# A change to a kernel

A Trainium2 kernel in raw Bass. Each change is traced through the code before it is run; then its result is given, and at the end why.

## The inputs

The reference program's inputs, by name, type and shape:

~~~text
x: float32 [4, 256, 256]
ctx_2048: float32 [4, 256, 256]
L0_ffn_router_weight: float32 [16, 256]
L0_ffn_router_bias: float32 [16]
L0_ffn_gate_up_proj: float32 [16, 256, 512]
L0_ffn_gate_up_proj_bias: float32 [16, 512]
L0_ffn_down_proj: float32 [16, 256, 256]
L0_ffn_down_proj_bias: float32 [16, 256]
~~~

## The kernel

This version passes the check below. Parts that the changes do not touch are left out, as marked.

~~~python
import math
from contextlib import ExitStack
import concourse.bass as bass
from concourse import mybir
F32 = mybir.dt.float32
F32R = mybir.dt.float32r
BF16 = mybir.dt.bfloat16
F16 = mybir.dt.float16
U32 = mybir.dt.uint32
I32 = mybir.dt.int32
ALU = mybir.AluOpType
ACT = mybir.ActivationFunctionType
AX = mybir.AxisListType
P = 128
# ... lines 15 to 18 left out
TOP_K = 4
WARM_UP = 36
def xattn_moe(nc, x, ctx_in, w_router, b_router, w_gu, b_gu, w_dn, b_dn, score_dram, out):
    B, S, D = x.shape
    E = w_router.shape[0]
    H = 16
    HD = D // H
    PAIRS = H // 2
    T = B * S
    NT = T // P
    TB = S // P
    KD = D // P
    F = w_dn.shape[1]
# ... lines 32 to 36 left out
    NB = T * TOP_K // P + E - 1
    NB_PAD = NB + NB % 2
    XG = 6
    LAST = 2
    NS = NB - LAST
    ST_RING, P_RING, O_RING = 4, 12, 4
    HALF = T * TOP_K // 2
    assert (B, TB, KD, FD, E, P * 8) == (4, 2, 2, 2, 16, T)
    y_dram = nc.dram_tensor("y_rows", (T, D + E), F32, kind="Internal").ap()
    pair_dram = nc.dram_tensor("pair_rows", (2 * HALF + 1 + P * NB_PAD, D), F32, kind="Internal").ap()
    with ExitStack() as es:
        def sb(name, shape, dt=F32):
            return es.enter_context(nc.sbuf_tensor(name, shape, dt))
        def sem(name):
            return es.enter_context(nc.semaphore(name))
        ps = es.enter_context(nc.psum_tensor("ps", [P, 8, 512], F32))
        SCORE, WORK, PVB = (0, 1, 2, 3), (4, 5, 6), 7
        ident = sb("ident", [P, P])
        ident_b = sb("ident_b", [P, P], BF16)
# ... lines 56 to 65 left out
        before_b = sb("before_b", [P, P], BF16)
        ones_b = sb("ones_b", [P, P], BF16)
        pair_v = sb("pair_v", [P, NT * TOP_K])
        pair_k = sb("pair_k", [P, NT * TOP_K])
        iota_h = sb("iota_h", [P, P], F16)
        zeros = sb("zeros", [P, D])
        b_down = sb("b_down", [P, D])
# ... lines 73 to 78 left out
        x_tok = sb("x_tok", [P, NT, D])
        ctx_tok = sb("ctx_tok", [P, NT, D])
        y_ext = sb("y_ext", [P, NT, D + E])
# ... lines 82 to 89 left out
        q_norm = sb("q_norm", [P, 2, TB, D])
        v_aug = sb("v_aug", [P, 2, TB, H, 32])
        neg_max = sb("neg_max", [P, 2, TB, 2, 2, 4])
# ... lines 93 to 100 stand in the diff
        wr_t = sb("wr_t", [P, KD, E])
        wr_mean = sb("wr_mean", [P, 1])
        neg_mr = sb("neg_mr", [P, TB])
# ... lines 104 to 106 left out
        idx_f = sb("idx_f", [P, NT, TOP_K])
# ... lines 108 to 120 left out
        vblk_g = sb("vblk_g", [P, NT * TOP_K])
        low_hot = stacks[:, 4 * W:4 * W + NT * TOP_K * P // 2].bitcast(F16).rearrange("p (j n) -> p j n", n=P)
        vblk_hot = sb("vblk_hot", [P, NT * TOP_K, P], F16)
        low_dist = mask_diag.rearrange("p a n -> p (a n)").bitcast(F16).rearrange("p (a n) -> p a n", n=P)
        live_b = sb("live_b", [P, 1], BF16)
        live_f = sb("live_f", [P, 1])
        pick = sb("pick", [P, NB_PAD], F32R)
        slots_t = sb("slots_t", [P, P], F32R)
# ... lines 129 to 135 stand in the diff
        xg = ctx_tok.rearrange("p t d -> p (t d)")[:, 0:XG * (D + E)].rearrange("p (r n) -> p r n", r=XG)
        v_flat = v_aug.rearrange("p a t h c -> p (a t h c)")
        gate = v_flat[:, 0:2 * F].rearrange("p (r f) -> p r f", r=2)
# ... lines 139 to 147 left out
        planes = w_all[:, 0:6, :].rearrange("p e n -> p (e n)")[:, 0:NT * TOP_K * D].rearrange("p (t k d) -> p t k d", t=NT, k=TOP_K)
# ... lines 149 to 161 left out
        w_mid = sem("w_mid")
# ... lines 163 to 167 left out
        dve_step = sem("dve_step")
# ... lines 169 to 185 left out
        o_evac = sem("o_evac")
        y_ready = sem("y_ready")
# ... lines 188 to 190 left out
        tables_ready = sem("tables_ready")
        zero_rows = sem("zero_rows")
# ... lines 193 to 202 stand in the diff
        mask_rep_ready = sem("mask_rep_ready")
        score_ready = sem("score_ready")
# ... lines 205 to 209 left out
        vblk_hot_ready = sem("vblk_hot_ready")
        low_ready = sem("low_ready")
        dist_ready = sem("dist_ready")
        act_hot_ready = sem("act_hot_ready")
        low_hot_ready = sem("low_hot_ready")
        late_high_ready = sem("late_high_ready")
# ... lines 216 to 220 left out
        slot_full = sem("slot_full")
        slot_tok_ready = sem("slot_tok_ready")
        block_e_full = sem("block_e_full")
        block_e_ready = sem("block_e_ready")
# ... lines 225 to 227 left out
        xt_ready = sem("xt_ready")
        gu_done = sem("gu_done")
        g_ready = sem("g_ready")
        u_ready = sem("u_ready")
# ... lines 232 to 278 left out
        PARTS = [(0, NT // 2), (NT // 2, NT - TB), (NT - TB, NT)]
# ... lines 280 to 292 left out
        slot_of = {u: i for i, u in enumerate(uses)}
        def by_act(n):
            return t_use(n)[2] == 1 or n == 0
        emptied = []
# ... lines 297 to 309 left out
        bank_of, before = [], []
        last_use = {}
        free, preamble = WORK + SCORE, None
        for u in steps + late:
# ... lines 314 to 317 left out
            if u in slot_of:
                bank = min(free, key=lambda k: last_use.get(k, -1))
# ... lines 320 to 336 left out
        def queries_out(eng, b, n):
            t, half, _ = t_use(n)
            u = ("T", b, n)
            eng.wait_ge(work_full, slot_of[u] + 1)
            if b >= 2:
                eng.wait_ge(st_full, 2 * UNITS * (b - 1))
            dst = q_t[:, b % 2, 4 * half:4 * half + 4, t * P:(t + 1) * P]
            src = ps[:, work_bank(u), :].rearrange("p (a q) -> p a q", a=4)
            if by_act(n):
# ... lines 346 to 353 stand in the diff
        block = es.enter_context(nc.Block())
        @block.sync
        def _(sp):
            def load_weights(e, done):
                sp.dma_start(w_all[:, e, 0:KD * 2 * F].rearrange("p (k n) -> p k n", k=KD),
                             w_gu[e].rearrange("(k p) n -> p k n", p=P)).then_inc(done, 16)
                sp.dma_start(w_all[:, e, KD * 2 * F:W].rearrange("p (k n) -> p k n", k=FD),
                             w_dn[e].rearrange("(k p) n -> p k n", p=P)).then_inc(done, 16)
            for b in range(B):
                sp.dma_start(x_tok[:, TB * b:TB * b + TB, :], x[b].rearrange("(t p) d -> p t d", p=P)
                             ).then_inc(x_in[b], 16)
                if b >= 1:
                    sp.dma_start(ctx_tok[:, TB * b:TB * b + TB, :], ctx_in[b].rearrange("(t p) d -> p t d", p=P)
# ... lines 367 to 373 stand in the diff
                for half in range(2):
                    sp.wait_ge(*emptied[slot_of[("M", b, half)]])
                    for s in range(2):
                        sp.dma_start(q_t[64 * s + 32:64 * s + 33, b % 2, 4 * half:4 * half + 4, :].bitcast(F32),
                                     max_t[4 * s:4 * s + 4, b % 2, half, :].bitcast(F32)
                                     ).then_inc(max_rows[b % 2][half], 16)
                    if 2 * b + half < 4:
                        e = 2 + 2 * b + half
                        if e == 4:
                            sp.wait_ge(small_t, 1)
                        load_weights(e, w_early)
                    if b >= 2:
                        sp.wait_ge(zero_rows, 1)
                        at = (b - 2) * (HALF + 1) + half * HALF // 2
# ... lines 388 to 390 left out
            sp.wait_ge(work_full, slot_of[("T", B - 1, 7)] + 1)
            for half in range(2):
                sp.wait_ge(max_rows[1][half], 64)
            for e in range(10, 14):
                load_weights(e, w_late)
            def biases(par):
                sp.wait_ge(st_full, 2 * UNITS * (B - 1 + par))
                sp.dma_start(bias_all[:, par * E // 2:(par + 1) * E // 2, :],
                             b_gu[par * E // 2:(par + 1) * E // 2, :].partition_broadcast(P)).then_inc(bias_in[par], 16)
            def y_rows(part):
                lo, hi = PARTS[part]
                sp.wait_ge(y_ready, hi)
                sp.wait_ge(score_ready, part + 1)
                sp.dma_start(y_dram[lo * P:hi * P, :].rearrange("(t p) d -> p t d", p=P),
                             y_ext[:, lo:hi, :]).then_inc(y_out, 16)
            biases(0)
# ... lines 407 to 416 stand in the diff
                load_weights(e, w_last)
            sp.wait_ge(xt_full, NB)
            for r in range(O_RING):
# ... lines 420 to 426 stand in the diff
                sp.dma_start(out[j].rearrange("(t p) d -> p t d", p=P), x_tok[:, 2 * j:2 * j + 2, :]
                             ).then_inc(out_dma, 16)
            sp.wait_ge(out_dma, 64)
        @block.gpsimd
        def _(pool):
            done = [0]
            def step(ins):
                done[0] += 1
                ins.then_inc(pool_step, 1)
            def settle():
                pool.wait_ge(pool_step, done[0])
            step(pool.memset(ident[:, :], 0.0))
            settle()
            pool.affine_select(out=ident[:, :], in_=ident[:, :], compare_op=ALU.not_equal, fill=1.0, base=0,
                               pattern=[[-1, P]], channel_multiplier=1).then_inc(consts, 1)
# ... lines 442 to 463 left out
            def values(b):
# ... lines 465 to 467 left out
                for t in range(TB):
                    pool.tensor_scalar(v_aug[:, b % 2, t, :, 0:HD],
                                       ctx_tok[:, TB * b + t, :].rearrange("p (h d) -> p h d", h=H),
                                       1.0, 1.0, ALU.mult, ALU.mult).then_inc(v_ready, 1)
            def select(u):
# ... lines 473 to 475 left out
                pool.affine_select(out=blk, in_=blk, compare_op=ALU.is_ge, fill=0.0, base=0,
                                   pattern=[[0, n], [1, P]], channel_multiplier=-1).then_inc(sel_done, 1)
            def ffn_tables():
# ... lines 479 to 486 stand in the diff
                pool.iota(pad_id[:, :], pattern=[[P, NB_PAD]], base=HALF + 1, channel_multiplier=1,
                          allow_small_or_imprecise_dtypes=True).then_inc(ffn_consts, 1)
                pool.iota(row_i[:, :], pattern=[[0, 1]], base=0, channel_multiplier=1).then_inc(ffn_consts, 1)
                pool.memset(ones_b[:, :], 1.0).then_inc(ffn_consts, 1)
                pool.memset(one_f[:, :], 1.0).then_inc(ffn_consts, 1)
                step(pool.memset(before_b[:, :], 0.0))
            def ffn_selects():
                settle()
                pool.affine_select(out=before_b[:, :], in_=before_b[:, :], compare_op=ALU.is_ge, fill=1.0, base=0,
                                   pattern=[[-1, P]], channel_multiplier=1).then_inc(ffn_consts, 1)
# ... lines 497 to 503 left out
            def hot_blocks(part, pairs):
                pool.wait_ge(vblk_ready, part + 1)
                for j in pairs:
                    pool.tensor_scalar(vblk_hot[:, j, :], iota_h[:, :], vblk_f[:, j:j + 1],
                                       pair_v[:, j:j + 1], ALU.is_equal, ALU.mult
                                       ).then_inc(vblk_hot_ready, 1)
# ... lines 510 to 517 left out
            pool.affine_select(out=ident_b[:, :], in_=ident_b[:, :], compare_op=ALU.not_equal, fill=1.0, base=0,
                               pattern=[[-1, P]], channel_multiplier=1).then_inc(consts, 1)
            pool.affine_select(out=mask_diag[:, :, :], in_=mask_diag[:, :, :], compare_op=ALU.is_ge, fill=NEG,
                               base=0, pattern=[[0, 4], [-1, P]], channel_multiplier=1).then_inc(consts, 1)
# ... lines 522 to 545 left out
            hot_blocks(0, pairs_of(0)[:4])
            counted(1)
            hot_blocks(0, pairs_of(0)[4:8])
# ... lines 549 to 554 stand in the diff
                                        ).then_inc(x_got[i % XG], 16)
            def rows_out(i):
                pool.wait_ge(o_ready, i + 1)
                pool.indirect_dma_start(out=pair_dram[:, :],
# ... lines 559 to 561 left out
            pool.wait_ge(y_out, 16 * len(PARTS))
# ... lines 563 to 572 left out
        def _(act):
            act.dma_start(ctx_tok[:, 0:TB, :], ctx_in[0].rearrange("(t p) d -> p t d", p=P)
                          ).then_inc(ctx_dma[0], 16)
            def stack_high(b):
                par = b % 2
                if b >= 2:
                    act.wait_ge(work_full, slot_of[("T", b - 2, 7)] + 1)
# ... lines 580 to 587 left out
            def keys_out(b, n):
                t, half, _ = t_use(n)
# ... lines 590 to 634 left out
            def spread(table, source, part, first, scale, peak):
# ... lines 636 to 642 left out
                act.activation(table[:, first:first + 4, :], low_dist[:, :, :], ACT.Relu, bias=peak,
                               scale=scale).then_inc(act_hot_ready, 1)
# ... lines 645 to 647 left out
            for kind, b, n in steps:
# ... lines 649 to 661 left out
                elif kind == "V" and n % 4 == 3:
                    if b == B - 1 and n == 7:
                        act.wait_ge(work_full, slot_of[("X", B - 1, 11)] + 1)
                        spread_lows(0, 0)
                    output_t(b, n // 4)
                elif kind == "Y":
# ... lines 668 to 674 stand in the diff
                spread(vblk_hot, vblk_g, part, first, -2.0 * HALF, pair_v[:, first:first + 1])
            top_exp(1)
            spread_lows(0, 4)
            spread_lows(0, 8)
            x1_turned(0)
            x1_turned(1)
            last_tokens()
# ... lines 682 to 689 stand in the diff
            def bias_in_bank(i):
                if i == 0:
                    act.wait_ge(block_e_ready, 1)
# ... lines 693 to 695 left out
                    act.wait_ge(bias_in[1], 16)
                expert.append(act.value_load(block_e[0:1, i:i + 1], min_val=0, max_val=E - 1))
# ... lines 698 to 707 stand in the diff
                act.activation(x_t[:, i % 3, :, :], ps[:, 2 + i % 2, 0:D].rearrange("p (k n) -> p k n", k=KD),
                               ACT.Copy).then_inc(xt_ready, 1)
# ... lines 710 to 713 left out
            def h_turned(i):
                act.wait_ge(ht_full, i + 1)
                fwait(act, dn_done, i - 1)
                act.activation(hid_t[:, i % 2, :, :], ps[:, 4 + i % 2, 0:F].rearrange("p (k n) -> p k n", k=FD),
                               ACT.Copy).then_inc(ht_ready, 1)
            def weighted(i):
                if i == 0:
                    act.wait_ge(y_out, 16 * len(PARTS))
                act.wait_ge(dn_done, i + 1)
                if i - O_RING < NS:
# ... lines 724 to 740 stand in the diff
        @block.vector
        def _(dve):
            done = [0]
            def step(ins):
                done[0] += 1
                ins.then_inc(dve_step, 1)
            def settle():
                dve.wait_ge(dve_step, done[0])
            def row_stats(i):
                step(dve.bn_stats(stats[:, i, :], x_tok[:, i, :]))
            def variance(b, which):
# ... lines 752 to 756 left out
                dve.tensor_scalar(var_eps[:, which, t], mv[:, t, 1], EPS, None, ALU.add).then_inc(var_ready, 1)
# ... lines 758 to 760 left out
            def tokens(b):
                dve.wait_ge(rstd_ready, B + b + 1)
                dve.wait_ge(v_ready, TB * (b + 1))
                for i in range(TB * b, TB * b + TB):
                    normalise(y[:, i, :], i, 1).then_inc(y_ready, 1)
# ... lines 766 to 825 left out
            def x1_rows(b):
                for t in range(TB):
                    i = TB * b + t
                    dve.wait_ge(*emptied[slot_of[("O", b, t)]])
                    dve.tensor_tensor(x_tok[:, i, :], x_tok[:, i, :], attn[:, t, :], ALU.add).then_inc(x1_ready, 1)
# ... lines 831 to 837 left out
            def centre_weights():
# ... lines 839 to 841 left out
                step(dve.tensor_scalar(wr_mean[0:E, :], wr_mean[0:E, :], -1.0 / D, None, ALU.mult))
                settle()
                dve.tensor_scalar(wr_sb[:, :], wr_sb[:, :], wr_mean[0:E, 0:1], None, ALU.add).then_inc(wr_centred, 1)
            def block_tables():
                dve.wait_ge(ffn_consts, 8)
                step(dve.tensor_copy(iota_h[:, :], iota_c[:, :]))
                step(dve.tensor_scalar(row_j[:, :], row_i[:, :], 7, None, ALU.bitwise_and))
                step(dve.tensor_scalar(row_e[:, :], row_i[:, :], 3, None, ALU.logical_shift_right))
# ... lines 850 to 856 stand in the diff
                                              ALU.subtract))
            def router_logit(part):
                lo, hi = PARTS[part]
                m = hi - lo
                t = slice(lo, hi)
# ... lines 862 to 864 left out
                dve.wait_ge(work_full, slot_of[u] + 1)
# ... lines 866 to 869 left out
                else:
                    for i in range(lo, hi):
                        ins = dve.scalar_tensor_tensor(logits[:, i, :], lg[:, i - lo, :], rstd[:, 1, i:i + 1], br_sb[:, :],
                                                       ALU.mult, ALU.add)
                    ins.then_inc(work_dve, 1)
                dve.wait_ge(*emptied[slot_of[u]])
# ... lines 876 to 901 left out
            def router_scores(part):
                lo, hi = PARTS[part]
                m = hi - lo
                t = slice(lo, hi)
                dve.wait_ge(tope_ready, part + 1)
                dve.wait_ge(mask_ready, part + 1)
                step(dve.tensor_tensor(logit_d[:, t, :], logit_e[:, t, :], mask[:, t, :], ALU.mult))
                settle()
                step(dve.tensor_reduce(top_s[:, t], logit_d[:, t, :], AX.X, ALU.add))
                settle()
                step(dve.reciprocal(top_r[:, t], top_s[:, t]))
                settle()
                dve.tensor_tensor(y_ext[:, t, D:D + E], logit_d[:, t, :],
                                  top_r[:, t].unsqueeze(2).to_broadcast([P, m, E]), ALU.mult).then_inc(score_ready, 1)
# ... lines 916 to 945 left out
            def hot_highs(part, pairs):
                dve.wait_ge(vblk_ready, part + 1)
                for j in pairs:
                    dve.tensor_scalar(vblk_hot[:, j, :], iota_h[:, :], vblk_f[:, j:j + 1],
                                      pair_v[:, j:j + 1], ALU.is_equal, ALU.mult
                                      ).then_inc(late_high_ready, 1)
            def live_blocks():
                dve.wait_ge(count_full, 1)
                step(dve.tensor_scalar(live_f[:, :], ps[:, 3, 0:1], row_thr[:, :], None, ALU.is_gt))
                settle()
                dve.tensor_copy(live_b[:, :], live_f[:, :]).then_inc(live_ready, 1)
# ... lines 957 to 963 left out
            def block_experts():
                dve.wait_ge(block_e_full, 1)
                dve.tensor_scalar(block_e[:, :], ps[:, 6, 0:NB_PAD], -1.0, float(E - 1), ALU.mult, ALU.add
                                  ).then_inc(block_e_ready, 1)
            def slot_tokens():
                found = ps[:, 3, 0:NB_PAD]
                dve.wait_ge(slot_full, 1)
                step(dve.tensor_scalar(late_f[:, :], found, 0.0, None, ALU.is_gt))
# ... lines 972 to 980 stand in the diff
                dve.scalar_tensor_tensor(slot_row[:, :], found, float(HALF), pad_f[:, :], ALU.add, ALU.add
                                         ).then_inc(slot_row_ready, 1)
# ... lines 983 to 995 left out
            for kind, b, n in steps:
# ... lines 997 to 1033 left out
                elif kind == "R":
                    places(b)
                    if b == 0:
                        router_scores(0)
            router_scores(1)
            scaled_means()
            router_logit(2)
# ... lines 1041 to 1054 stand in the diff
                dve.tensor_scalar(gate[:, i % 2, :], ps[:, i % 2, 0:2 * F:2], LIMIT, None, ALU.min
                                  ).then_inc(g_ready, 1)
            def up_out(i):
                fwait(dve, h_ready, i - 1)
                dve.tensor_scalar(up[:, i % 2, :], ps[:, i % 2, 1:2 * F:2], LIMIT, -LIMIT, ALU.min, ALU.max
                                  ).then_inc(u_ready, 1)
# ... lines 1061 to 1065 left out
            def hidden(i):
                dve.wait_ge(u_ready, i + 1)
# ... lines 1068 to 1071 left out
            def last_rows():
                dve.wait_ge(slots_full, 1)
                dve.wait_ge(slot_tok_ready, 1)
                dve.wait_ge(y_out, 16 * len(PARTS))
                step(dve.tensor_tensor(last_tok[:, :], pad_f[:, NS:NB], slot_tok[:, NS:NB], ALU.add))
                settle()
            def row_hots(k):
                for n in (2 * k, 2 * k + 1):
                    dve.tensor_scalar(row_hot[n // NT][:, n % NT, :], iota_c[:, :], float(n % NT * P),
                                      last_tok[:, n // NT:n // NT + 1], ALU.add, ALU.is_equal).then_inc(row_hot_ready, 1)
# ... lines 1082 to 1091 left out
            def planes_of(tiles):
                for t in range(tiles.start, tiles.stop):
                    dve.wait_ge(back[t], 16)
                step(dve.tensor_tensor(planes[:, tiles, 0:2, :], planes[:, tiles, 0:2, :], planes[:, tiles, 2:4, :], ALU.add))
                settle()
                step(dve.tensor_tensor(planes[:, tiles, 0, :], planes[:, tiles, 0, :], planes[:, tiles, 1, :], ALU.add))
                settle()
            def out_rows(tiles):
                j = tiles.start // TB
                dve.wait_ge(last_full, j + 1)
# ... lines 1102 to 1115 stand in the diff
                i = slot_of[use]
                if before[i] is not None:
                    pe.wait_ge(*emptied[before[i]])
                return work_bank(use)
            def stacks_t(b, n):
# ... lines 1121 to 1124 left out
                t, half, which = t_use(n)
                bank = claim(("T", b, n))
                src = (q_stack, k_stack)[which]
                for j in range(4):
                    pair = 4 * half + j
                    tr = pe.transpose(ps[:, bank, j * P:(j + 1) * P],
                                      src[:, b % 2, t, 2 * pair:2 * pair + 2, :].bitcast(F32)
                                      .rearrange("p h c -> p (h c)"), ident[:, :])
                tr.then_inc(work_full, 1)
            def row_scores(b, n):
# ... lines 1135 to 1138 left out
                if n % 6 == 0:
                    for m in range(4):
                        pe.wait_ge(*emptied[slot_of[("T", b, 4 * (n // 6) + m)]])
                if n == 0:
                    pe.wait_ge(consts, 15)
                for j in range(np_):
                    for s in range(2):
                        rows = slice(64 * s, 64 * s + 64)
                        pe.matmul(ps[:, banks[s], j * keys:(j + 1) * keys],
                                  q_t[rows, b % 2, p0 + j, t * P:(t + 1) * P],
                                  k_t[rows, b % 2, p0 + j, 0:keys], start=(j == 0), stop=True,
                                  skip_group_check=True)
                for s in range(2):
                    diag = ps[:, banks[s], :].rearrange("p (a k) -> p a k", k=keys)[:, :, keys - P:keys]
                    pe.matmul(diag, ident_b[:, :], mask_diag[:, 0:np_, :], start=False, stop=True,
                              skip_group_check=True).then_inc(work_full, 1)
# ... lines 1155 to 1234 left out
            def router_logits(part, i):
# ... lines 1236 to 1242 left out
                else:
                    pe.wait_ge(*emptied[slot_of[("Y", B - 1, i - lo)]])
                mm = logits_of(part, i)
                if i == hi - 1:
                    mm.then_inc(work_full, 1)
            def ranks(part):
                lo, hi = PARTS[part]
                bank = claim(("R", part, 0))
# ... lines 1251 to 1253 left out
                mm = pe.matmul(ps[:, bank, 0:(hi - lo) * E], before_b[:, :], mask[:, lo:hi, :].rearrange("p t e -> p (t e)"),
                               start=True, stop=True, skip_group_check=True)
                for t in range(hi - 1):
                    at = max(t + 1, lo)
                    mm = pe.matmul(ps[:, bank, (at - lo) * E:(hi - lo) * E].rearrange("p (t e) -> p t e", e=E), ones_b[:, :],
                                   mask[:, t, :].unsqueeze(1).to_broadcast([P, hi - at, E]),
                                   start=False, stop=True, skip_group_check=True)
                mm.then_inc(work_full, 1)
            def counts():
                pe.wait_ge(mask_rep_ready, len(PARTS))
                pe.wait_ge(exp_done, 2 * UNITS * B)
                for t in range(NT):
                    mm = pe.matmul(ps[:, 3, 0:1], mask_rep[:, t, :, :].rearrange("p e j -> p (e j)"), ones_b[:, 0:1],
                                   start=(t == 0), stop=(t == NT - 1))
                mm.then_inc(count_full, 1)
            def places():
# ... lines 1270 to 1280 stand in the diff
                    mm = pe.matmul(ps[:, 2, 0:P], vblk_hot[:, j, :], low_hot[:, j, :], start=(j == 0),
                                   stop=(j == NT * TOP_K - 1))
                if part == len(PARTS) - 1:
                    mm.then_inc(slots_full, 1)
            def block_slots():
                pe.wait_ge(pick_ready, 1)
                pe.wait_ge(tables_ready, 1)
                pe.matmul(ps[:, 6, 0:NB_PAD], expert_of[:, :], pick[:, :], start=True, stop=True,
                          skip_group_check=True).then_inc(block_e_full, 1)
                pe.wait_ge(slots_t_ready, 1)
                pe.matmul(ps[:, 3, 0:NB_PAD], slots_t[:, :], pick[:, :], start=True, stop=True,
                          skip_group_check=True).then_inc(slot_full, 1)
            def fill(bank, times):
                for _ in range(times):
                    pe.matmul(ps[:, bank, :], ident_b[:, :], before_b[:, :].unsqueeze(1).to_broadcast([P, 4, P]),
                              start=True, stop=True)
# ... lines 1297 to 1299 left out
            def router_t():
                pe.wait_ge(wr_centred, 1)
                for k in range(KD):
                    tr = pe.transpose(ps[:, 7, k * E:(k + 1) * E], wr_sb[:, k * P:(k + 1) * P], ident[0:E, 0:E])
                tr.then_inc(small_t, 1)
            for kind, b, n in steps:
# ... lines 1306 to 1325 left out
                elif kind == "D":
                    fill(PVB, n)
                elif kind == "L":
                    router_logits(b, PARTS[b][1] - 1)
                elif kind == "R":
                    ranks(b)
            def open_banks():
                pe.wait_ge(exp_done, 2 * UNITS * B)
                for bank in range(2):
# ... lines 1335 to 1348 stand in the diff
            router_logits(2, NT - 1)
            ranks(2)
# ... lines 1351 to 1361 stand in the diff
                for k in range(KD):
                    tr = pe.transpose(ps[:, 2 + i % 2, k * P:(k + 1) * P], xg[:, i % XG, k * P:(k + 1) * P], ident[:, :])
                tr.then_inc(xt_full, 1)
            def gate_up(i):
                if i == 0:
                    pe.wait_ge(w_early, 6 * 32)
                if i == 6:
                    pe.wait_ge(w_mid, 4 * 32)
# ... lines 1370 to 1376 left out
                pe.wait_ge(xt_ready, i + 1)
                for k in range(KD):
                    mm = pe.matmul(o, x_t[:, i % 3, k, :],
                                   w_all[:, bass.ds(e, 1), k * 2 * F:(k + 1) * 2 * F].rearrange("p a n -> p (a n)"),
                                   start=False, stop=(k == KD - 1), skip_group_check=True)
                mm.then_inc(gu_done, 1)
            def h_turn(i):
                pe.wait_ge(h_ready, i + 1)
                fwait(pe, ht_ready, i - 1)
                for f in range(FD):
                    tr = pe.transpose(ps[:, 4 + i % 2, f * P:(f + 1) * P], hid[:, i % 2, f * P:(f + 1) * P], ident[:, :])
                tr.then_inc(ht_full, 1)
            def down(i):
                e = pe.value_load(block_e[0:1, i:i + 1], min_val=0, max_val=E - 1)
                fwait(pe, o_ready, i - 1)
                o = ps[:, 6 + i % 2, 0:D]
                pe.wait_ge(ht_ready, i + 1)
                for f in range(FD):
                    at = KD * 2 * F + f * D
                    mm = pe.matmul(o, hid_t[:, i % 2, f, :],
# ... lines 1397 to 1414 stand in the diff
                if k == 0:
# ... lines 1416 to 1422 stand in the diff
                    if k == LAST - 1 and t % TB == 1:
# ... lines 1424 to 1430 stand in the diff
                if i == NS + 1:
                    down(i - 2)
                gate_up(i)
                if i >= 2 and i != NS + 1:
                    down(i - 2)
                if i >= 1:
# ... lines 1437 to 1448 stand in the diff
                last_sum(i)
_INS = ['x', 'ctx_2048', 'L0_ffn_router_weight', 'L0_ffn_router_bias', 'L0_ffn_gate_up_proj',
# ... lines 1451 to 1468 left out
~~~

## The check

Each version is built for the chip and then run in the instruction-level simulator with its race detector on. The run must end, and the outputs must be finite and agree with the reference within bounds. A version can fail by a data race, a semaphore race, a deadlock, NaN or inf, wrong values, a read of memory that it has not written, or a refusal by the build. The simulator fills memory that was never written with NaN and refuses most reads of bytes that still belong to an earlier tile.

## Change 1, to the kernel above

~~~diff
--- before.py
+++ after.py
@@ -93,8 +93,10 @@
         max_t = stacks[0:PAIRS, 2 * half_st:E * W - 10 * W].rearrange("p (a h s) -> p a h s", a=2, h=2).bitcast(F32R)
         o_t = sb("o_t", [P, 4, S])
         r_den = sb("r_den", [P, TB, H])
-        score_t = sb("score_t", [P, NT, P])
-        attn = score_t[:, 0:NT // 2, :].rearrange("p (t a) n -> p t (a n)", t=TB)
+        score_t = sb("score_t", [P, NT, P], F32R)
+        score_st = sb("score_st", [P, NT, 4 * E], F32R)
+        b_stack = sb("b_stack", [P, D], F32R)
+        attn = sb("attn", [P, TB, D])
         y_t = sb("y_t", [P, KD, 2, S])
         wr_sb = w_all[0:E, 4, 0:D]
         br_sb = sb("br_sb", [P, E])
@@ -129,7 +131,6 @@
         pad_f = sb("pad_f", [P, NB_PAD])
         late_f = sb("late_f", [P, NB_PAD])
         pair_i = sb("pair_i", [P, NB_PAD], I32)
-        tile_i = sb("tile_i", [P, NB_PAD], I32)
         slot_tok = sb("slot_tok", [P, NB_PAD], I32)
         slot_row = sb("slot_row", [P, NB_PAD], I32)
         block_e = sb("block_e", [P, NB_PAD], I32)
@@ -193,10 +194,15 @@
         x1_ready = sem("x1_ready")
         pairs_zero = sem("pairs_zero")
         b_down_in = sem("b_down_in")
+        score_hi = sem("score_hi")
+        score_lo = sem("score_lo")
+        b_stack_ready = sem("b_stack_ready")
+        b_rows_full = sem("b_rows_full")
+        b_rows_ready = sem("b_rows_ready")
         score_t_full = sem("score_t_full")
         score_t_ready = sem("score_t_ready")
-        b_rows_full = sem("b_rows_full")
-        b_rows_ready = sem("b_rows_ready")
+        tail_open = sem("tail_open")
+        x1_put = sem("x1_put")
         topd_ready = sem("topd_ready")
         tope_ready = sem("tope_ready")
         mask_ready = sem("mask_ready")
@@ -346,8 +352,10 @@
                 eng.activation(dst, src, ACT.Copy).then_inc(work_act, 1)
             else:
                 eng.tensor_copy(dst, src).then_inc(work_dve, 1)
-        def row_bank(b):
-            return (0, 1, 0, 5)[b]
+        def score_part(half):
+            return score_st.rearrange("p t (a c e) -> p t a c e", a=2, c=2)[:, :, :, half, :]
+        def score_twice():
+            return y_ext[:, :, D:D + E].unsqueeze(2).to_broadcast([P, NT, 2, E])
         def pairs_of(part):
             lo, hi = PARTS[part]
             return range(lo * TOP_K, hi * TOP_K)
@@ -367,7 +375,8 @@
                                  ).then_inc(ctx_dma[b], 16)
             sp.dma_start(wr_sb[:, :], w_router[:, :]).then_inc(small_in, 16)
             sp.dma_start(br_sb[:, :], b_router.partition_broadcast(P)).then_inc(small_in, 16)
-            sp.dma_start(b_down[0:E, :], b_dn[:, :]).then_inc(b_down_in, 16)
+            for a in range(4):
+                sp.dma_start(b_down[a * E:(a + 1) * E, :], b_dn[:, :]).then_inc(b_down_in, 16)
             load_weights(0, w_early)
             load_weights(1, w_early)
             for b in range(B):
@@ -407,10 +416,12 @@
             y_rows(0)
             biases(1)
             sp.wait_ge(pv_done, 2 * B)
-            for e in range(6, 10):
+            for e in (6, 7):
                 load_weights(e, w_mid)
             y_rows(1)
             y_rows(2)
+            for e in (8, 9):
+                load_weights(e, w_mid)
             sp.wait_ge(slots_full, 1)
             sp.wait_ge(x_got[3], 16)
             for e in range(14, 16):
@@ -420,7 +431,7 @@
                 sp.wait_ge(o_out[r], 16 * len(range(r, NS, O_RING)))
             for t in range(NT):
                 at = t * TOP_K * P + t // (NT // 2)
-                sp.dma_start(planes[:, t, :, :], pair_dram[at:at + TOP_K * P, :].rearrange("(k p) d -> p k d", p=P)
+                sp.dma_start(planes[:, t, :, :], pair_dram[at:at + TOP_K * P, :].rearrange("(p k) d -> p k d", p=P)
                              ).then_inc(back[t], 16)
             for j in range(4):
                 sp.wait_ge(sum_ready, 2 * j + 2)
@@ -479,8 +490,8 @@
                 pool.iota(iota_c[:, :], pattern=[[1, P]], base=0, channel_multiplier=0,
                           allow_small_or_imprecise_dtypes=True).then_inc(ffn_consts, 1)
                 for h in range(2):
-                    pool.iota(pair_v[:, h * HALF // P:(h + 1) * HALF // P], pattern=[[TOP_K * P, NT // 2], [(P, -P)[h], TOP_K]],
-                              base=(-HALF, (TOP_K - 1) * P + 1)[h], channel_multiplier=1,
+                    pool.iota(pair_v[:, h * HALF // P:(h + 1) * HALF // P], pattern=[[TOP_K * P, NT // 2], [(1, -1)[h], TOP_K]],
+                              base=(-HALF, TOP_K)[h], channel_multiplier=TOP_K,
                               allow_small_or_imprecise_dtypes=True).then_inc(ffn_consts, 1)
                 pool.iota(pair_k[:, :], pattern=[[0, NT], [1, TOP_K]], base=0, channel_multiplier=0,
                           allow_small_or_imprecise_dtypes=True).then_inc(ffn_consts, 1)
@@ -549,6 +560,11 @@
             rsqrt(B - 1, 1)
             hot_blocks(0, pairs_of(0)[8:12])
             counted(2)
+            hot_blocks(1, pairs_of(1)[4:8])
+            hot_blocks(2, pairs_of(2)[0:2])
+            pool.wait_ge(score_hi, 1)
+            pool.tensor_tensor(score_part(1), score_twice(), score_part(0).bitcast(F32), ALU.subtract
+                               ).then_inc(score_lo, 1)
             def gather(i):
                 pool.indirect_dma_start(out=xg[:, i % XG, :], out_offset=None, in_=y_dram[:, :],
                                         in_offset=bass.IndirectOffsetOnAxis(ap=slot_tok[:, i:i + 1], axis=0)
@@ -668,7 +684,7 @@
                     tokens_turned(b)
             def scores_turned(half):
                 act.wait_ge(score_t_full, half + 1)
-                act.activation(score_t[0:E, half * NT // 2:(half + 1) * NT // 2, :], ps[0:E, (7, 5)[half], :]
+                act.activation(score_t[0:4 * E, half * NT // 2:(half + 1) * NT // 2, :], ps[0:4 * E, (7, 5)[half], :]
                                .rearrange("p (t n) -> p t n", n=P), ACT.Copy).then_inc(score_t_ready, 1)
             def spread_highs(part, first):
                 act.wait_ge(spread_ready, part)
@@ -682,8 +698,9 @@
             spread_lows(0, 12)
             top_exp(2)
             spread_highs(1, 16)
-            spread_highs(1, 20)
             spread_highs(2, 28)
+            act.wait_ge(score_ready, len(PARTS))
+            act.activation(score_part(0), score_twice(), ACT.Copy).then_inc(score_hi, 1)
             act.wait_ge(slots_full, 1)
             act.activation(slots_t[:, :], ps[:, 2, 0:P], ACT.Copy).then_inc(slots_t_ready, 1)
             expert = []
@@ -698,10 +715,10 @@
                 fwait(act, u_ready, i - 1)
                 act.activation(ps[:, i % 2, :], bias_all[:, bass.ds(expert[i], 1), :].rearrange("p a n -> p (a n)"),
                                ACT.Copy).then_inc(bias_put, 1)
+            scores_turned(0)
+            scores_turned(1)
             bias_in_bank(0)
             bias_in_bank(1)
-            scores_turned(0)
-            scores_turned(1)
             def x_turned(i):
                 act.wait_ge(xt_full, i + 1)
                 fwait(act, gu_done, i - 2)
@@ -724,17 +741,32 @@
                     fwait(act, o_out[i % O_RING], 16 * (i // O_RING))
                 act.activation(o_sb[:, i % O_RING, :], ps[:, 6 + i % 2, 0:D], ACT.Copy,
                                scale=xg[:, i % XG, bass.ds(expert[i] + D, 1)]).then_inc(o_ready, 1)
+            def x1_in_bank(j):
+                if j == 0:
+                    act.wait_ge(b_rows_ready, 4)
+                if j < 2:
+                    act.wait_ge(tail_open, 1)
+                else:
+                    act.wait_ge(u_ready, NB - 3 + j)
+                act.activation(ps[:, (2, 3, 1, 0)[j], :], x_tok[:, TB * j:TB * j + TB, :].rearrange("p t d -> p (t d)"),
+                               ACT.Copy).then_inc(x1_put, 1)
             x_turned(0)
             x_turned(1)
             for i in range(NB + 2):
                 if i == NS + 1:
                     weighted(i - 2)
+                if i == NB - 1:
+                    x1_in_bank(0)
+                    x1_in_bank(1)
                 if i < NB:
                     sigmoid(i)
                 if i >= 2 and i != NS + 1:
                     weighted(i - 2)
                 if 1 <= i <= NB:
                     h_turned(i - 1)
+                if i == NB:
+                    x1_in_bank(2)
+                    x1_in_bank(3)
                 if i + 2 < NB:
                     x_turned(i + 2)
                     bias_in_bank(i + 2)
@@ -850,7 +882,7 @@
                 settle()
                 step(dve.tensor_scalar(row_0[:, :], row_j[:, :], 0.0, None, ALU.is_equal))
                 step(dve.tensor_scalar(row_f[:, :], row_e[:, :], -1.0, float(E - 1), ALU.mult, ALU.add))
-                step(dve.tensor_scalar(pair_k[:, :], pair_k[:, :], 1.0 / 32, None, ALU.mult))
+                step(dve.tensor_scalar(pair_k[:, :], pair_k[:, :], 1.0 / (2 * HALF), None, ALU.mult))
                 settle()
                 dve.tensor_copy(expert_of[:, :], row_f[:, :].to_broadcast([P, P])).then_inc(tables_ready, 1)
                 step(dve.scalar_tensor_tensor(row_thr[:, :], row_j[:, :], float(P), row_0[:, :], ALU.mult,
@@ -972,9 +1004,7 @@
                 settle()
                 step(dve.scalar_tensor_tensor(pair_i[:, :], found, float(HALF), late_f[:, :], ALU.add, ALU.subtract))
                 settle()
-                step(dve.tensor_scalar(tile_i[:, :], pair_i[:, :], 2, (NT - 1) * P, ALU.logical_shift_right, ALU.bitwise_and))
-                settle()
-                dve.scalar_tensor_tensor(slot_tok[:, :], pair_i[:, :], P - 1, tile_i[:, :], ALU.bitwise_and, ALU.bitwise_or
+                dve.tensor_scalar(slot_tok[:, :], pair_i[:, :], 2, None, ALU.logical_shift_right
                                          ).then_inc(slot_tok_ready, 1)
                 step(dve.scalar_tensor_tensor(pad_f[:, :], found, 0.0, pad_id[:, :], ALU.is_equal, ALU.mult))
                 settle()
@@ -1041,14 +1071,30 @@
             router_top(2)
             hot_highs(0, pairs_of(0)[12:16])
             places(2)
+            router_scores(2)
             hot_lows(1, pairs_of(1))
+            live_blocks()
             hot_lows(2, pairs_of(2))
-            hot_highs(2, pairs_of(2)[0:4])
-            live_blocks()
-            router_scores(2)
+            hot_highs(2, pairs_of(2)[2:4])
             picks()
             block_experts()
             slot_tokens()
+            def bias_stack():
+                dve.wait_ge(b_down_in, 64)
+                step(dve.tensor_copy(b_stack[0:4 * E, :], b_down[0:4 * E, :]))
+                settle()
+                dve.tensor_tensor(b_stack[2 * E:4 * E, :], b_down[2 * E:4 * E, :], b_stack[2 * E:4 * E, :].bitcast(F32),
+                                  ALU.subtract).then_inc(b_stack_ready, 1)
+            def bias_rows(j):
+                if j == 0:
+                    dve.wait_ge(y_ready, NT)
+                dve.wait_ge(b_rows_full, j + 1)
+                rows = ps[:, 4 + j, :].rearrange("p (t d) -> p t d", t=TB)
+                dve.tensor_tensor(x_tok[:, TB * j:TB * j + TB, :], rows, x_tok[:, TB * j:TB * j + TB, :], ALU.add
+                                  ).then_inc(b_rows_ready, 1)
+            bias_stack()
+            for j in range(4):
+                bias_rows(j)
             def gate_out(i):
                 dve.wait_ge(gu_done, i + 1)
                 fwait(dve, glu_ready, i - 1)
@@ -1102,14 +1148,14 @@
                 dve.tensor_tensor(x_tok[:, tiles, :], planes[:, tiles, 0, :],
                                   ps[:, (2, 3, 1, 0)[j], :].rearrange("p (t d) -> p t d", t=TB)[:, tiles.start - 2 * j:tiles.stop - 2 * j, :],
                                   ALU.add).then_inc(sum_ready, tiles.stop - tiles.start)
-            for j in range(4):
-                dve.wait_ge(b_rows_full, j + 1)
-                rows = ps[:, (2, 3, 1, 0)[j], :].rearrange("p (t d) -> p t d", t=TB)
-                dve.tensor_tensor(rows, rows, x_tok[:, 2 * j:2 * j + 2, :], ALU.add).then_inc(b_rows_ready, 1)
-            for tiles in (slice(0, 2), slice(2, 4), slice(4, 6), slice(6, 7), slice(7, 8)):
-                planes_of(tiles)
-            for j in range(4):
-                out_rows(slice(2 * j, 2 * j + 2))
+            for j in range(3):
+                planes_of(slice(2 * j, 2 * j + 2))
+            out_rows(slice(0, 2))
+            planes_of(slice(6, 7))
+            out_rows(slice(2, 4))
+            out_rows(slice(4, 6))
+            planes_of(slice(7, 8))
+            out_rows(slice(6, 8))
         @block.tensor
         def _(pe):
             def claim(use):
@@ -1270,11 +1316,10 @@
                 pe.wait_ge(live_ready, 1)
                 pe.matmul(ps[:, 3, 8:9], before_b[:, :], live_b[:, :], start=True, stop=True).then_inc(place_full, 1)
             def slots(part):
-                if part == 0:
-                    pe.wait_ge(vblk_hot_ready, 12)
-                pe.wait_ge(act_hot_ready, (4, 6, 7)[part])
+                pe.wait_ge(vblk_hot_ready, (12, 16, 18)[part])
+                pe.wait_ge(act_hot_ready, (4, 5, 6)[part])
                 fwait(pe, low_hot_ready, part)
-                pe.wait_ge(late_high_ready, (4, 4, 8)[part])
+                pe.wait_ge(late_high_ready, (4, 4, 6)[part])
                 if part == 0:
                     pe.wait_ge(exp_done, 2 * UNITS * B)
                 for j in pairs_of(part):
@@ -1335,14 +1380,24 @@
                     mm = pe.matmul(ps[:, bank, :], ident_b[:, :], before_b[:, :].unsqueeze(1).to_broadcast([P, 4, P]),
                                    start=True, stop=True)
                 mm.then_inc(banks_open, 1)
-            def scores_t():
-                pe.wait_ge(score_ready, len(PARTS))
-                pe.wait_ge(o_evac, 2 * B)
-                pe.wait_ge(*emptied[slot_of[("R", 2, 0)]])
-                for half in range(2):
-                    for t in range(NT // 2):
-                        tr = pe.transpose(ps[0:E, (7, 5)[half], t * P:(t + 1) * P], y_ext[:, half * NT // 2 + t, D:D + E], ident[:, :])
-                    tr.then_inc(score_t_full, 1)
+            def scores_t(half):
+                if half == 0:
+                    pe.wait_ge(score_lo, 1)
+                    pe.wait_ge(o_evac, 2 * B)
+                    pe.wait_ge(*emptied[slot_of[("R", 2, 0)]])
+                for t in range(NT // 2):
+                    tr = pe.transpose(ps[0:4 * E, (7, 5)[half], t * P:(t + 1) * P],
+                                      score_st[:, half * NT // 2 + t, :].bitcast(F32), ident[:, :])
+                tr.then_inc(score_t_full, 1)
+            def down_rows(j):
+                pe.wait_ge(b_stack_ready, 1)
+                pe.wait_ge(score_t_ready, 2)
+                if j == 2:
+                    pe.wait_ge(block_e_ready, 1)
+                for t in range(TB):
+                    mm = pe.matmul(ps[:, 4 + j, t * D:(t + 1) * D], score_t[0:4 * E, TB * j + t, :], b_stack[0:4 * E, :],
+                                   start=(t == 0), stop=True, skip_group_check=True)
+                mm.then_inc(b_rows_full, 1)
             x1_turn(0)
             x1_turn(1)
             router_logits(2, NT - 2)
@@ -1351,11 +1406,18 @@
             counts()
             open_banks()
             slots(0)
+            fill(4, 3)
             slots(1)
             places()
+            fill(4, 2)
             slots(2)
             block_slots()
-            scores_t()
+            scores_t(0)
+            fill(3, 2)
+            scores_t(1)
+            fill(3, 2)
+            for j in range(4):
+                down_rows(j)
             def x_turn(i):
                 pe.wait_ge(x_got[i % XG], 16 * (i // XG + 1))
                 fwait(pe, xt_ready, i - 1)
@@ -1397,18 +1459,12 @@
                                    w_all[:, bass.ds(e, 1), at:at + D].rearrange("p a n -> p (a n)"),
                                    start=(f == 0), stop=(f == FD - 1))
                 mm.then_inc(dn_done, 1)
-            def down_rows(j):
-                bank = (2, 3, 1, 0)[j]
-                if j == 0:
-                    pe.wait_ge(b_down_in, 16)
-                    pe.wait_ge(score_t_ready, 2)
-                    pe.wait_ge(xt_ready, NB)
-                if j >= 2:
-                    pe.wait_ge(u_ready, NB - 3 + j)
-                for t in range(TB):
-                    mm = pe.matmul(ps[:, bank, t * D:(t + 1) * D], score_t[0:E, TB * j + t, :], b_down[0:E, :],
-                                   start=(t == 0), stop=True, skip_group_check=True)
-                mm.then_inc(b_rows_full, 1)
+            def open_tail():
+                pe.wait_ge(xt_ready, NB)
+                for bank in (2, 3):
+                    mm = pe.matmul(ps[:, bank, :], ident_b[:, :], before_b[:, :].unsqueeze(1).to_broadcast([P, 4, P]),
+                                   start=True, stop=True)
+                mm.then_inc(tail_open, 1)
             def last_sum(i):
                 k = i - NS
                 pe.wait_ge(o_ready, i + 1)
@@ -1416,7 +1472,7 @@
                     pe.wait_ge(row_hot_ready, LAST * NT)
                 for t in range(NT):
                     if k == 0 and t % TB == 0:
-                        pe.wait_ge(b_rows_ready, t // TB + 1)
+                        pe.wait_ge(x1_put, t // TB + 1)
                     mm = pe.matmul(ps[:, (2, 3, 1, 0)[t // TB], (t % TB) * D:(t % TB + 1) * D],
                                    row_hot[k][:, t, :], o_sb[:, i % O_RING, :],
                                    start=False, stop=(k == LAST - 1), skip_group_check=True)
@@ -1424,7 +1480,7 @@
                         mm.then_inc(last_full, 1)
             pe.wait_ge(block_e_ready, 1)
             pe.wait_ge(slot_row_ready, 1)
-            fill(4, 8)
+            fill(3, 5)
             x_turn(0)
             x_turn(1)
             for i in range(NB):
@@ -1437,12 +1493,10 @@
                     h_turn(i - 1)
                 if i + 2 < NB:
                     x_turn(i + 2)
-            down_rows(0)
+                if i == NB - 1:
+                    open_tail()
             down(NB - 2)
-            down_rows(1)
             h_turn(NB - 1)
-            down_rows(2)
-            down_rows(3)
             last_sum(NS)
             down(NB - 1)
             for i in range(NS + 1, NB):
~~~

### Trace

1. Hunks in order.
   - `score_t` becomes F32R; `score_st`, `b_stack` and a separate `attn` are new; `tile_i` goes.
   - Semaphores `score_hi`, `score_lo`, `b_stack_ready`, `tail_open`, `x1_put` are added.
   - `row_bank` goes; `score_part` and `score_twice` come.
   - `b_down` is loaded four times. Weight loads 6–9 are split around `y_rows`. The read-back becomes `"(p k) d -> p k d"`.
   - `pair_v` is renumbered and the `pair_k` scale becomes 1/4096.
   - Pool gains four plus two high hots and the low score part; ACT loses `spread_highs(1, 20)` and gains the high part.
   - `scores_turned` works on 64 rows and runs before `bias_in_bank`. `x1_in_bank` is new on ACT.
   - DVE gets `bias_stack` and `bias_rows`, a shorter `slot_tokens` and a new tail order.
   - PE: `slots` counts, `fill` calls on banks 4 and 3, a split `scores_t`, `down_rows` moved to banks 4–7, `open_tail`, `last_sum` on `x1_put`.

2. Do the stacked bias terms line up? `"p t (a c e)"` with a=c=2 and E=16 gives columns 0–15 hi, 16–31 lo, 32–47 hi, 48–63 lo. `b_stack` rows 0–31 are hi and 32–63 lo. The 64-row product is (hi+lo)(hi+lo). `b_down_in` gets 4 × 16 = 64, equal to `dve.wait_ge(b_down_in, 64)`. `settle()` stands between the copy and the subtraction. The layout agrees.

3. Pair numbering, NT=8, HALF=2048.
   - First half: -2048 + 512t + 4p + k, so the row is 512t + 4p + k and `pair_i >> 2` is 128t + p.
   - Second half: 4 + 512t' + 4p - k. At t'=0, p=0, k=3 this is 1, row 2049, which is `at` for t=4 (4·512 + 1). `pair_i` there is 2048 + 1 - 1 = 2048, token 512. At t'=3, p=127, k=0 the value is 2048, row 4096, token 1023.
   - Values reach 2048, which F16 `vblk_hot` holds exactly.
   - ACT builds four columns from one bias `pair_v[:, first:first + 1]` with scale `-2.0 * HALF`. The old step of 128 per k matched k/32; the new step of 1 matches k/4096. The lines that apply `pair_k` are left out, but the constants move together.

4. High hots and counts.
   - Pool makes pairs 0–11, 20–23, 24–25: 12, 16, 18.
   - ACT makes low tables to count 4, then pairs 16–19 and 28–31: 5, 6.
   - DVE makes 12–15 and 26–27: 4, 6.
   - All 32 pairs are covered and the waits `(12, 16, 18)`, `(4, 5, 6)`, `(4, 4, 6)` match.

5. Does the score chain deadlock? Pool waits `score_hi`; ACT waits `score_ready` 3, which comes from `router_scores(2)`; that needs `tope_ready` 3 from `top_exp(2)`, earlier on ACT. Pool's `score_lo` depends on nothing later on Pool. No cycle appears in the printed waits.

6. `down_rows` in banks 4–7. Banks 7 and 5 hold the transposed scores until ACT's two copies, covered by `pe.wait_ge(score_t_ready, 2)`. Bank 6 holds the block experts until `block_e_ready`, waited at j=2. Within a bank, t=0 starts and clears the bank's bits, so t=1 without start overwrites its own columns. The main loop's first `h_turn(0)` waits `h_ready`, which DVE gives after all `bias_rows`, so reuse of 4–7 is ordered.

7. `fill(4, 3)` after `slots(0)`: could bank 4 still be read? `slots(0)` waits `act_hot_ready` 4, behind `x1_turned(1)`, and `late_high_ready` 4, behind `router_top(2)`. Only the part-2 ranks are read later, by `places(2)`. Their bank comes from the left-out allocator. The explicit `emptied[slot_of[("R", 2, 0)]]` before writing banks 7 and 5 is compatible with bank 5, but it is not shown; nothing is concluded from it.

8. `fill(3, 2)` after `scores_t(0)`: what lives in bank 3? Just before, `block_slots()` issues `pe.matmul(ps[:, 3, 0:NB_PAD], slots_t[:, :], pick[:, :], ...).then_inc(slot_full, 1)`. The reader is DVE: `found = ps[:, 3, 0:NB_PAD]`, then `dve.wait_ge(slot_full, 1)` and several dependent instructions: `late_f`, `settle()`, `pair_i`, `settle()`, `slot_tok`, `pad_f`, `settle()`, and finally `slot_row`, which reads `found` again and increments `slot_row_ready`.

9. Which wait on PE separates that reading from the fill? PE's list is `block_slots()`, `scores_t(0)`, `fill(3, 2)`.
   - `scores_t(0)` waits `score_lo` 1, `o_evac` 2·B and the emptied ranks. `score_lo` goes back to `score_hi`, then `score_ready` 3, given by `router_scores(2)`. DVE issues that before `hot_lows(1, ...)`, `picks()`, `block_experts()` and `slot_tokens()`. It is already met before `slot_full` fires.
   - `o_evac` and the rank emptying also belong to earlier work.
   - `fill` prints no wait before its matmuls, which write `ps[:, bank, :]`, all 512 columns, with `start=True`.
   - The only wait for the reader, `pe.wait_ge(slot_row_ready, 1)`, stands after `down_rows`, before `fill(3, 5)`. The previous version's single `fill(4, 8)` stood behind that wait and in another bank.

10. Timing by hand: after `slot_full`, PE runs four transposes and then two 512-column matmuls into bank 3, while DVE still has a chain with several settles that reads `found` four times. The write and the reads are unordered and probably overlap. The Trainium skill's PSUM page says a TensorE write and a VectorE read on one bank and quadrant at the same time raise a collision, and that the hardware does not arbitrate. If the fill wins, `found` becomes a 0/1 mask, so `slot_row` would also be wrong.

11. The second `fill(3, 2)`, after `scores_t(1)`, has the same gap. `down_rows(0)` waits `b_stack_ready`, after `slot_tokens` on DVE, but only after both fills.

12. Remaining places. `open_tail` waits `xt_ready` NB, so banks 2 and 3 have been evacuated; `tail_open` gates ACT's writes, and `x1_put` counts 1–4 match `t // TB + 1`. Banks 1 and 0 wait `u_ready` NB-1 and NB, the last reads of those banks. Since `bias_rows` updates `x_tok` and ACT waits `b_rows_ready` 4, those bytes are ready. The split weight loads still reach `w_mid` 4·32.

13. Weighing. The first fault met is the pair of bank-3 fills against DVE's reads in `slot_tokens`; no printed line orders them on any schedule, and a race detector should report it before wrong outputs are compared. Wrong slot rows would be the consequence otherwise. The forecast is a data race on PSUM bank 3.

Verdict before the run: it fails with a data race (chance of passing: 6 in 100).

### Result

The version failed with a data race.

~~~text
PsumBankConflict: PSUM bank conflict (core 0): DVE READ(ps) and the earlier PE WRITE(ps) both use PSUM bank 3, partitions 0-31, and nothing orders them: the earlier instruction is PE instruction #768 and engine DVE is only synchronized with PE instructions through #756.
Prior Instruction I-4846 :  PE Matmult out=[dt.float32@ps_set+1536:[[4096, 128], [1, 512]]] in=[dt.bfloat16@before_b_set:[[128, 128], [0, 4], [1, 128]], dt.bfloat16@ident_b_set:[[128, 128], [1, 128]]] start_tensor_calc=True stop_tensor_calc=True tile_size=(128, 128) tile_position=(0, 0) 
Current Instruction I-3127 : DVE TensorScalarPtr wait:S[slot_full]>=1 out=[dt.float32@late_f_set:[[48, 128], [1, 48]]] in=[dt.float32@ps_set+1536:[[4096, 128], [1, 48]], 0] op0=AluOpType.is_gt reverse0=False op1=AluOpType.bypass reverse1=False apply_transpose=False is_tensor_scalar_addr=False is_scalar_tensor_tensor=False is_tensor_tensor_scan=False negate_second_output=False  update:S[dve_step]++1
~~~

## Trying a fix

Step 9 already found this fault, and step 11 its second site: DVE's `late_f` read of bank 3, behind only `slot_full`, meets the unordered `fill(3, 2)` write I-4846, PE instruction #768; DVE is synchronized only through #756. Bank 4 is idle until `down_rows(0)`, so both fills move there.

~~~diff
--- before.py
+++ after.py
@@ -1414,7 +1414,7 @@
             block_slots()
             scores_t(0)
-            fill(3, 2)
+            fill(4, 2)
             scores_t(1)
-            fill(3, 2)
+            fill(4, 2)
             for j in range(4):
                 down_rows(j)
~~~

Bank 4 already took `fill(4, 3)` and `fill(4, 2)`, and the next printed use is PE's `down_rows(0)`, which starts fresh; DVE reads it only after `b_rows_full`. `fill(3, 5)` stays behind `slot_row_ready`. No count, wait or space total changes. The risk is a second fault that this one hid, in the bias rows, the tail or the left-out lines. Chance of passing: 85 in 100.

The patched version passed the check.

The run confirms that both bank 3 fills, moved together, were the only fault the check found; it was not run on a chip. The patch cures it: every dummy matmul stays and no wait is added. "Bank 4 is idle" holds in the printed lines only; which earlier uses the left-out allocator puts in bank 4, and what orders them before the fills, is not shown. The guarded `fill(3, 5)` needs no mending.

## Why change 1 failed

A write to a PSUM bank needs a wait, placed before it, that covers the other engine's last read of that bank in the same quadrants. The message and the code both bear this out. Before the change, PE passed `pe.wait_ge(slot_row_ready, 1)` before the dummy matmuls of `fill(4, 8)`, and these wrote another bank.

A chip's results could be wrong (not run). If the accesses overlap, they collide, as step 10 says. If a fill's write lands before DVE's last read, it overwrites `found`, even with no overlap.

The trace in hindsight. The forecast was right, by the real cause; steps 8 to 11 decided it. Step 11 includes the second fill, to whose last matmul the message likely points: if #756 is the `slot_full` matmul, 4 + 2 + 4 + 2 = 12 instructions later is #768. The numbering is not explained, so this stays likely.

Step 9 claims too much once and is false once. "It is already met before `slot_full` fires" is unproven: `score_hi` precedes the `slots_t` copy on ACT, but `score_lo` comes from Pool and nothing printed orders it against `slot_full`. "The only wait for the reader" is false: `b_stack_ready` also follows the reads on DVE, as step 11 says. Neither opens a path that protects the reads.

The counts in step 4 and the rows in step 3 recompute correctly. Step 7 left bank 4 open on left-out allocator lines. The patched version keeps `fill(4, 3)` and the first `fill(4, 2)`, and its run reported no conflict there; the left-out lines that order them remain unseen.

To carry over. When dummy matmuls are added to keep PE busy, find the last reader of the bank they overwrite and a PE wait, placed before them, that follows that read.
